# A change to a kernel

A Trainium2 kernel in Tile for eight cores. Each change is traced through the code before it is run; then its result is given, and at the end why.

## The inputs

From the reference program:

~~~python
kernel_name = 'mk_rec_standalone_d1_rec_r8_745814'
_drawn_inputs = setup_float32
def setup_float32(seed: int=0):
    np.random.seed(seed)
    _w = jnp.asarray
    def _rec_inputs():
        import jax
        import jax.numpy as jnp
        _rk = jax.random.key(0)
        r_x0 = -0.000292821 + 1.00034 * jax.random.normal(jax.random.fold_in(_rk, 1), (512, 32, 64), jnp.float32)
        return r_x0
    r_x0 = _rec_inputs()
    def _L0_rec_setup():
        import jax, jax.numpy as jnp
        import numpy as np
        B, M, D = (256, 32, 64)
        SIZES = (128, 128, 128)
        def _cin(x0, Ws, bs):
            h = x0
            outs = []
            n = len(Ws)
            for i in range(n):
                H = h.shape[1]
                Wk = Ws[i].reshape(Ws[i].shape[0], H, M)
                xk = jax.nn.relu(jnp.einsum('bhd,bmd,ohm->bod', h, x0, Wk) + bs[i][None, :, None])
                if i != n - 1:
                    half = xk.shape[1] // 2
                    outs.append(xk[:, :half])
                    h = xk[:, half:]
                else:
                    outs.append(xk)
            return jnp.concatenate([o.sum(axis=-1) for o in outs], axis=1)
        key = jax.random.key(0)
        ks = jax.random.split(key, 7)
        x0 = jax.random.normal(ks[0], (B, M, D), dtype=jnp.float32)
        inp = {'x0': x0}
        prev = M
        for i, s in enumerate(SIZES):
            inp[f'W{i + 1}'] = jax.random.normal(ks[1 + 2 * i], (s, prev * M), dtype=jnp.float32) * 0.05
            inp[f'b{i + 1}'] = jnp.zeros((s,), dtype=jnp.float32)
            prev = s // 2 if i != len(SIZES) - 1 else s
        return inp
    _L0_rec_all = _L0_rec_setup()
    _L0_rec_in = {k: v for k, v in _L0_rec_all.items() if k in ('W1', 'b1', 'W2', 'b2', 'W3', 'b3')}
    del _L0_rec_all
    return {'r_x0': r_x0, 'L0_rec_W1': _L0_rec_in['W1'], 'L0_rec_b1': _L0_rec_in['b1'], 'L0_rec_W2': _L0_rec_in['W2'], 'L0_rec_b2': _L0_rec_in['b2'], 'L0_rec_W3': _L0_rec_in['W3'], 'L0_rec_b3': _L0_rec_in['b3']}
def setup_float32(seed=0):
    import zlib
    import numpy as np
    out = dict(_drawn_inputs(seed))
    spreads = {'L0_rec_b1': (0.0, 0.34), 'L0_rec_b2': (0.0, 0.398), 'L0_rec_b3': (0.0, 0.358)}
    factors = {}
    for name, (base, spread) in spreads.items():
        noise = np.random.default_rng([zlib.crc32(name.encode()), seed]).standard_normal(out[name].shape)
        drawn = base * np.exp(spread * noise) if base else spread * noise
        out[name] = jnp.asarray(drawn.astype(out[name].dtype))
    for name, factor in factors.items():
        out[name] = (out[name] * factor).astype(out[name].dtype)
    return out
def setup_inputs():
    return {k: jnp.asarray(v).astype(jnp.bfloat16) for k, v in setup_float32(0).items()}
~~~

## The kernel

This version passes the check below.

~~~python
import concourse.bass as bass
from concourse import mybir
from concourse.masks import make_identity
BF = mybir.dt.bfloat16
F32 = mybir.dt.float32
ALU = mybir.AluOpType
ACT = mybir.ActivationFunctionType
AX = mybir.AxisListType
NCH = 8
CW = 512
def input_shard_spec():
    cores = ("core_a", "core_b", "hbm")
    return {"r_x0": (cores, None, None), "L0_rec_W2": (cores, None), "L0_rec_W3": (cores, None)}
def view(t, off, dims):
    base = t[:]
    return bass.AP(base.tensor, base.offset + off, [list(base.ap[0])] + [list(d) for d in dims])
def kernel(tc, ins, outs):
    nc = tc.nc
    with (
        tc.sbuf_pool(name="const", bufs=1) as cp,
        tc.sbuf_pool(name="bp", bufs=4) as bp,
        tc.sbuf_pool(name="b1p", bufs=3) as b1p,
        tc.sbuf_pool(name="zp", bufs=9) as zp,
        tc.sbuf_pool(name="zgp", bufs=10) as zgp,
        tc.sbuf_pool(name="ap", bufs=3) as ap_,
        tc.psum_pool(name="psb", bufs=8) as psb,
        tc.tile_pool(name="dram", bufs=1, space=bass.MemoryType.DRAM) as dp,
        tc.manual_schedule(),
        nc.allow_low_precision(reason="bf16 operands; sums are fp32 inside, stored at output precision"),
    ):
        body(tc, nc, ins, outs, cp, bp, b1p, zp, zgp, ap_, psb, dp)
def body(tc, nc, ins, outs, cp, bp, b1p, zp, zgp, ap_, psb, dp):
    x, out = ins["r_x0"], outs[0]
    W1, W2, W3 = ins["L0_rec_W1"], ins["L0_rec_W2"], ins["L0_rec_W3"]
    xt = x[:, :, :].rearrange("b m d -> m b d")
    xm = dp.tile([48, 4096], BF, name="xm")
    b01 = [cp.tile([128, 4, CW], BF, name=f"b01_{c}") for c in range(2)]
    xr01 = cp.tile([32, 2, CW], BF, name="xr01")
    xr0 = cp.tile([128, 2, CW], BF, name="xr0")
    xr1 = cp.tile([128, 2, CW], BF, name="xr1")
    zr01 = cp.tile([128, 2, CW], BF, name="zr01")
    zr = cp.tile([128, 2, CW], BF, name="zr")
    w1 = cp.tile([128, 32, 32], BF, name="w1")
    wq = [cp.tile([64, 1024], BF, name=f"wq{i}") for i in range(2)]
    wmine = [cp.tile([128, 256], BF, name=f"wmine{i}") for i in range(2)]
    wall = [cp.tile([128, 8, 256], BF, name=f"wall{i}") for i in range(2)]
    every = [cp.tile([48, 8, 256], BF, name="every0"), cp.tile([16, 8, 256], BF, name="every1")]
    fins = [cp.tile([48, 256], BF, name="fin0"), cp.tile([16, 256], BF, name="fin1")]
    braw = cp.tile([128, 3], BF, name="braw")
    bias = cp.tile([128, 3], F32, name="bias")
    ident = cp.tile([128, 128], BF, name="ident")
    id2 = cp.tile([128, 64], BF, name="id2")
    E = cp.tile([128, 4, 128], BF, name="E")
    S = cp.tile([128, 4, 128], BF, name="S")
    xs = cp.tile([128, 2, CW], BF, name="xs")
    warm = cp.tile([128, CW], BF, name="warm")
    wx = cp.tile([128, 49, 48], BF, name="wx")
    V = cp.tile([128, 20, 32], BF, name="V")
    w1T = cp.tile([128, 5, 128], BF, name="w1T")
    w3c = cp.tile([128, 16, 128], BF, name="w3c")
    acc12 = cp.tile([128, 64], BF, name="acc12")
    acc3 = cp.tile([128, 64], BF, name="acc3")
    xmf = xm[:, :]
    def bd(v, d=64):
        return v.rearrange("m (b d) -> m b d", d=64)
    def xrows(row, dims, lo, n):
        return bass.AP(xmf.tensor, xmf.offset + row * 4096 + lo, [list(d) for d in dims] + [[1, n]])
    A2 = [None] * NCH
    A3 = [None] * NCH
    S12 = [None] * NCH
    B = [None] * NCH
    B1 = [None] * NCH
    P1 = [None] * NCH
    P2 = [None] * NCH
    Z1 = [None] * NCH
    Z2 = [None] * NCH
    Z3 = [None] * NCH
    def stage_x(lo, hi):
        b = slice(lo // 64, hi // 64)
        nc.sync.dma_start(out=bd(xm[0:32, lo:hi]), in_=xt[:, b])
        nc.sync.dma_start(out=bd(xm[32:48, lo:hi]), in_=xt[0:16, b])
    def load_l1(c, last=nc.sync):
        lo = c * CW
        b1 = b1p.tile([128, 4, CW], BF, name="b1")
        for t, (row, step) in enumerate(((0, 0), (1, 4), (1, 0), (3, 4))):
            (nc.sync if t < 3 else last).dma_start(
                out=b1[:, t], in_=xrows(row, [[step * 4096, 4], [4096, 32]], lo, CW)
            )
        B1[c] = b1
    def load_b(c, k=0, n=16):
        lo = c * CW
        if B[c] is None:
            B[c] = bp.tile([128, 16, CW], BF, name="b")
        step = min(n, 8)
        for k0 in range(k, k + n, step):
            for j in range(2):
                nc.sync.dma_start(
                    out=B[c][64 * j : 64 * j + 64, k0 : k0 + step],
                    in_=xrows(16 * j + k0, [[0, 64], [4096, step]], lo, CW),
                )
    sel = {}
    def sel_mm(c, ks):
        for k in ks:
            p = psb.tile([128, CW], F32, name="pb")
            nc.tensor.matmul(p[:], E[:, k], xs[:, c], start=True, stop=True)
            sel[c, k] = p
    def sel_cp(c, ks):
        for k in ks:
            nc.scalar.copy(out=B[c][:, k], in_=sel.pop((c, k))[:])
    def sel_b(c, ks):
        for k in ks:
            sel_mm(c, (k,))
            sel_cp(c, (k,))
    def rem_mm(c, g, zz):
        P1[c] = psb.tile([128, CW], F32, name="pb")
        rs = slice(32 * g, 32 * g + 32)
        nc.tensor.matmul(P1[c][:], w1T[rs, 4], zz, start=True, stop=False, tile_position=(32 * g, 0))
    def rem01(c, eng):
        eng.tensor_tensor(
            out=zr01[0:32, c], in0=xs[0:32, c], in1=xr01[:, c], op=ALU.mult
        )
    def load_xr(q, c, n):
        for xr, row in ((xr0, 0), (xr1, 16)):
            nc.sync.dma_start(out=xr[0 : 32 * n, q], in_=xrows(row, [[CW, n], [4096, 32]], c * CW, CW))
    def rem(q, n):
        nc.vector.tensor_tensor(
            out=zr[0 : 32 * n, q], in0=xr0[0 : 32 * n, q], in1=xr1[0 : 32 * n, q], op=ALU.mult
        )
    def rem_mms(q, c, n):
        for g in range(n):
            rem_mm(c + g, g, zr[32 * g : 32 * g + 32, q])
    def z1(c):
        z, b1 = zp.tile([128, 4, CW], BF, name="z"), B1[c]
        nc.vector.tensor_tensor(out=z[:, 0:3], in0=b1[:, 0:3], in1=b1[:, 1:4], op=ALU.mult)
        nc.vector.tensor_tensor(out=z[:, 3], in0=b1[:, 3], in1=b1[:, 0], op=ALU.mult)
        Z1[c] = z
    def l1(c, late=None):
        l1_mm(c, late)
        l1_act(c)
    def l1_mm(c, late=None):
        if late is not None:
            P1[c] = psb.tile([128, CW], F32, name="pb")
        p = P1[c]
        for i, t in enumerate(range(4)):
            nc.tensor.matmul(p[:], w1T[:, t], Z1[c][:, t], start=late is not None and i == 0, stop=late is None and i == 3)
        if late is not None:
            nc.tensor.matmul(p[:], w1T[:, 4], late, start=False, stop=True)
    def l1_act(c):
        p = P1[c]
        a2 = ap_.tile([128, CW], BF, name="a2")
        nc.scalar.activation(a2[0:64], p[64:128], ACT.Relu, bias=bias[64:128, 0:1])
        nc.scalar.activation(a2[64:128], p[64:128], ACT.Relu, bias=bias[64:128, 0:1])
        A2[c] = a2
    def s1(c):
        s12 = ap_.tile([128, CW], BF, name="s12")
        nc.scalar.activation(s12[0:64], P1[c][0:64], ACT.Relu, bias=bias[0:64, 0:1])
        S12[c] = s12
    def prod_v(c, a, ks):
        n, k = len(ks), ks[0]
        z = zp.tile([128, 4, CW], BF, name="z")
        nc.vector.tensor_tensor(
            out=z[:, 0:n], in0=a[:].unsqueeze(1).broadcast_to([128, n, CW]), in1=B[c][:, k : k + n], op=ALU.mult
        )
        return [(k + i, z[:, i]) for i in range(n)]
    def prod_g(c, a, k):
        zg = zgp.tile([128, CW], BF, name="zg")
        nc.gpsimd.tensor_tensor(out=zg[:], in0=a[:], in1=B[c][:, k], op=ALU.mult)
        return [(k, zg[:])]
    def prods(c, a, npool, low=False, mid={}):
        zs, zd = [], []
        kp = range(0, npool) if low else range(16 - npool, 16)
        lo, hi = (npool, 16) if low else (0, 16 - npool)
        for k in kp:
            zs += prod_g(c, a, k)
        for i, k in enumerate(range(lo, hi, 4)):
            zd += prod_v(c, a, range(k, min(k + 4, hi)))
            if i in mid:
                mid[i]()
        return zd + zs
    def macs(p, w, zz, between):
        for i, (k, z) in enumerate(zz):
            nc.tensor.matmul(p[:], wcols(w, k), z, start=i == 0, stop=i == 15)
            if i in between:
                between[i]()
    def l2(c, between={}, s=True):
        p = psb.tile([128, CW], F32, name="pb")
        P2[c] = p
        macs(p, 0, Z2[c], between)
        a3 = ap_.tile([128, CW], BF, name="a3")
        nc.scalar.activation(a3[0:64], p[64:128], ACT.Relu, bias=bias[64:128, 1:2])
        nc.scalar.activation(a3[64:128], p[64:128], ACT.Relu, bias=bias[64:128, 1:2])
        A3[c] = a3
        if s:
            s2(c)
    def s2(c):
        nc.scalar.activation(S12[c][64:128], P2[c][0:64], ACT.Relu, bias=bias[0:64, 1:2])
    def l3(c, between={}):
        p = psb.tile([128, CW], F32, name="pb")
        macs(p, 1, Z3[c], between)
        r = ap_.tile([128, CW], BF, name="r3")
        for b in range(8):
            nc.scalar.activation(
                r[:, 64 * b : 64 * b + 64], p[:, 64 * b : 64 * b + 64], ACT.Relu,
                bias=bias[:, 2:3], accum_out=acc3[:, 8 * c + b : 8 * c + b + 1],
            )
    def red(c):
        nc.vector.tensor_reduce(
            out=acc12[:, 8 * c : 8 * c + 8], in_=S12[c][:].rearrange("p (b d) -> p b d", d=64), axis=AX.X, op=ALU.add
        )
    def load_w(i, hq):
        W = (W2, W3)[i][:, :]
        nc.sync.dma_start(
            out=wq[i][32 * hq : 32 * hq + 32, 0:1023],
            in_=bass.AP(W.tensor, W.offset + 1024 * hq, [[1, 2], [2048, 16], [1, 1023]]),
        )
    def turn_w(i):
        for j in range(2):
            nc.vector.transpose(
                out=wmine[i][64 * j : 64 * j + 64].rearrange("p (o k s) -> p k s o", o=16, s=2),
                in_=view(wq[i], 16 * j, [[2, 8], [32, 32]]),
            )
    def send_w(cc, i):
        inc = cc.remote_dma_broadcast_einops(
            wall[i][:], wmine[i][:], remote_sem=cc.sems[2 + i], repeat="R p f -> S p R f"
        )
        cc.wait_inc(cc.sems[2 + i], inc, acquire=[wall[i][:]])
    def wcols(w, k):
        return wall[w][:].rearrange("p r f -> p (r f)")[:, k : k + 16 * 127 + 1 : 16]
    nc.sync.dma_start(out=bd(xs[0:32, 0]), in_=xt[:, 0:8])
    load_w(0, 0)
    load_w(0, 1)
    nc.sync.dma_start(out=bd(xs[0:32, 1]), in_=xt[:, 8:16])
    nc.scalar.preload_act_table(ACT.Relu)
    nc.sync.dma_start(out=bd(xm[0:32, 0:1024]), in_=xt[:, 0:16])
    for h in range(2):
        xr = xr01[16 * h : 16 * h + 16].rearrange("m c n -> m (c n)")
        nc.sync.dma_start(out=bd(xr), in_=xt[16 - 16 * h : 32 - 16 * h, 0:16])
    for i, n in enumerate(("L0_rec_b1", "L0_rec_b2", "L0_rec_b3")):
        nc.sync.dma_start(out=braw[:, i : i + 1], in_=ins[n][:].unsqueeze(1))
    nc.vector.memset(warm[:], 0.0)
    nc.vector.memset(xs[32:64], 0.0)
    nc.vector.memset(xs[64:128], 0.0)
    nc.vector.memset(S[:], 0.0)
    nc.gpsimd.memset(ident[:], 0.0)
    make_identity(nc, ident[:], nomemset=True)
    nc.gpsimd.memset(E[:], 0.0)
    nc.gpsimd.dma_start(out=w1[:], in_=W1[:, :])
    pw = psb.tile([128, CW], F32, name="pb")
    for _ in range(6):
        nc.tensor.matmul(pw[:], warm[:, 0:128], warm[:], start=True, stop=True)
    nc.vector.tensor_reduce(
        out=id2[:, 0:32], in_=ident[:].rearrange("p (r c) -> p c r", r=4), axis=AX.X, op=ALU.add
    )
    nc.vector.tensor_copy(out=id2[:, 32:64], in_=id2[:, 0:32])
    idb = id2[0:32, :]
    for t, (step, g) in enumerate(((1, 0), (2, 4))):
        nc.vector.tensor_copy(
            out=S[0:32, t:4:2].rearrange("p t (g i) -> p t g i", g=4),
            in_=bass.AP(idb.tensor, idb.offset + t, [list(idb.ap[0]), [step, 2], [g, 4], [1, 32]]),
        )
    turn_w(0)
    for c in range(2):
        nc.scalar.copy(out=zr01[32:64, c], in_=warm[32:64, :])
        nc.scalar.copy(out=zr01[64:128, c], in_=warm[64:128, :])
    shared = [every[0][:], every[1][:], wall[0][:], wall[1][:]]
    with tc.collective(replica_groups=[list(range(8))], shared_outs=shared, sems=4) as cc:
        src = ident[0:32, :]
        src = bass.AP(src.tensor, src.offset, [list(src.ap[0]), [1, 4], [16, 2], [0, 64]])
        nc.gpsimd.tensor_copy(out=E[0:32].rearrange("p k (j h) -> p k j h", j=2), in_=src)
        send_w(cc, 0)
        nc.gpsimd.tensor_copy(out=wx[:, 0:32, 32:48], in_=w1[:, :, 0:16])
        load_b(0, 4, 4)
        load_b(0, 8, 4)
        load_b(0, 12, 4)
        load_w(1, 0)
        load_w(1, 1)
        load_b(1, 8, 4)
        load_b(1, 12, 4)
        load_b(1, 4, 4)
        stage_x(1024, 2048)
        load_l1(2)
        load_xr(0, 2, 2)
        load_b(2)
        load_l1(3)
        load_b(3, 0, 8)
        stage_x(2048, 4096)
        load_b(3, 8, 8)
        ps = []
        for c in range(2):
            for t in range(4):
                p = psb.tile([128, CW], F32, name="pb")
                nc.tensor.matmul(p[:], S[:, t], xs[:, c], start=True, stop=True)
                ps.append(p)
        for t in range(4):
            nc.scalar.copy(out=b01[0][:, t], in_=ps[t][:])
        nc.scalar.copy(out=b01[1][:, 0], in_=ps[4][:])
        B1[0], B1[1] = b01
        nc.vector.tensor_copy(out=wx[:, 0:32, 0:32], in_=w1[:])
        nc.vector.tensor_copy(out=wx[:, 32:48, 0:32], in_=w1[:, 0:16, :])
        nc.vector.tensor_copy(out=wx[:, 32:48, 32:33], in_=w1[:, 0:16, 0:1])
        nc.vector.tensor_copy(out=wx[:, 32, 33:48], in_=w1[:, 0, 1:16])
        for t0, step, off, s0 in ((0, 384, 0, 1), (128, 128, 49, 0)):
            nc.vector.tensor_tensor(
                out=view(V, t0, [[step, 2], [32, 4], [1, 32]]),
                in0=view(wx, off + s0, [[2, 2], [4, 4], [49, 32]]),
                in1=view(wx, off + 48 * s0, [[96, 2], [192, 4], [49, 32]]),
                op=ALU.add,
            )
        nc.vector.tensor_copy(out=V[:, 4, :], in_=view(wx, 49, [[49, 32]]))
        nc.vector.tensor_copy(out=V[:, 16:20, :], in_=view(wx, 16, [[0, 4], [49, 32]]))
        z = zp.tile([128, 4, CW], BF, name="z")
        rem01(0, nc.gpsimd)
        rem01(1, nc.gpsimd)
        for t in range(4):
            nc.vector.tensor_tensor(out=z[:, t], in0=b01[0][:, t], in1=b01[0][:, (t + 1) % 4], op=ALU.mult)
        Z1[0] = z
        nc.vector.tensor_copy(out=bias[:], in_=braw[:])
        pt = psb.tile([128, 1024], BF, name="pb")
        for t in range(5):
            nc.tensor.transpose(
                pt[:, 128 * t : 128 * t + 128], V[:, 4 * t : 4 * t + 4, :].rearrange("p s i -> p (s i)"), ident[:]
            )
        nc.scalar.copy(out=w1T[:], in_=pt[:, 0:640].rearrange("p (t o) -> p t o", o=128))
        nc.scalar.copy(out=b01[1][:, 2], in_=ps[6][:])
        nc.vector.tensor_copy(out=b01[1][:, 1], in_=ps[5][:])
        nc.vector.tensor_copy(out=b01[1][:, 3], in_=ps[7][:])
        z1(1)
        sel_b(0, (0, 1))
        l1(0, late=zr01[:, 0])
        sel_b(0, (2, 3))
        sel_mm(1, (0, 1, 2))
        sel_cp(1, (0,))
        l1_mm(1, late=zr01[:, 1])
        l1_act(1)
        sel_cp(1, (1, 2))
        zP = [prod_g(0, A2[0], k) for k in (0, 1, 14, 15)]
        zB = prod_v(0, A2[0], range(4, 8))
        zC = prod_v(0, A2[0], range(8, 12))
        zA = prod_v(0, A2[0], (2, 3))
        zD = prod_v(0, A2[0], (12, 13))
        Z2[0] = zB + zP[0] + zC + zP[1] + zA + zD + zP[2] + zP[3]
        l2(0, {3: lambda: sel_b(1, (3,))}, s=False)
        s1(0)
        turn_w(1)
        zP = prod_g(1, A2[1], 13) + prod_g(1, A2[1], 14)
        send_w(cc, 1)
        zP += prod_g(1, A2[1], 15)
        zA = prod_v(1, A2[1], range(0, 4))
        zC = prod_v(1, A2[1], range(8, 12))
        zD = prod_v(1, A2[1], range(12, 13))
        zQ = sum((prod_g(0, A3[0], k) for k in range(12, 16)), [])
        zB = prod_v(1, A2[1], range(4, 8))
        Z2[1] = zA + zC + zD + zP + zB
        z3A = prod_v(0, A3[0], range(0, 4))
        l2(1, s=False)
        s2(0)
        s1(1)
        s2(1)
        z1(2)
        rem(0, 2)
        z3B = prod_v(0, A3[0], range(4, 8))
        z3C = prod_v(0, A3[0], range(8, 12))
        Z3[0] = z3A + z3B + z3C + zQ
        l3(0, {3: lambda: (rem_mms(0, 2, 2), l1(2))})
        s1(2)
        Z3[1] = prods(1, A3[1], 4)
        Z2[2] = prods(2, A2[2], 4, mid={0: lambda: z1(3)})
        l3(1, {11: lambda: l1(3)})
        l2(2)
        s1(3)
        red(0)
        red(1)
        load_l1(4)
        load_xr(1, 4, 4)
        load_b(4)
        Z2[3] = prods(3, A2[3], 4, low=True)
        z1(4)
        load_l1(5)
        l2(3)
        load_b(5)
        Z3[2] = prods(2, A3[2], 4, mid={0: lambda: rem(1, 4)})
        l3(2, {7: lambda: (rem_mms(1, 4, 4), l1(4))})
        s1(4)
        red(2)
        Z3[3] = prods(3, A3[3], 4)
        z1(5)
        l3(3, {11: lambda: l1(5)})
        s1(5)
        red(3)
        Z2[4] = prods(4, A2[4], 4, low=True)
        load_l1(6)
        l2(4)
        load_b(6)
        Z2[5] = prods(5, A2[5], 4, low=True)
        z1(6)
        load_l1(7)
        def fin_half(i, lo, n, which):
            pf = psb.tile([128, 1024], BF, name="pb")
            nc.tensor.transpose(pf[0:n, 0:128], (acc12, acc3)[which][:, lo : lo + n], ident[:])
            nc.vector.tensor_copy(out=fins[i][:, 128 * which : 128 * which + 128], in_=pf[0:n, 0:128])
        def last_l3(c):
            r = ap_.tile([128, CW], BF, name="r3")
            for lo, n in ((0, 256), (256, 128), (384, 64), (448, 64)):
                p = psb.tile([128, 256], F32, name="pb")
                for i, (k, z) in enumerate(Z3[c]):
                    nc.tensor.matmul(p[:, 0:n], w3c[:, k], z[:, lo : lo + n], start=i == 0, stop=i == 15)
                col = 8 * c + lo // 64
                if lo != 384:
                    for b in range(n // 64):
                        nc.scalar.activation(
                            r[:, lo + 64 * b : lo + 64 * b + 64], p[:, 64 * b : 64 * b + 64], ACT.Relu,
                            bias=bias[:, 2:3], accum_out=acc3[:, col + b : col + b + 1],
                        )
                else:
                    nc.vector.tensor_scalar(
                        out=r[:, lo : lo + n], in0=p[:, 0:n], scalar1=bias[:, 2:3], scalar2=0.0, op0=ALU.add, op1=ALU.max
                    )
                    nc.vector.tensor_reduce(
                        out=acc3[:, col : col + 1], in_=r[:, lo : lo + n].rearrange("p (b d) -> p b d", d=64),
                        axis=AX.X, op=ALU.add,
                    )
                if lo == 0:
                    fin_half(1, 48, 16, 0)
        def send(cc, i):
            inc = cc.remote_dma_broadcast_einops(
                every[i][:], fins[i][:], remote_sem=cc.sems[i], repeat="R p f -> S p R f"
            )
            cc.wait_inc(cc.sems[i], inc, acquire=[every[i][:]])
        def store(i, lo, n):
            nc.sync.dma_start(out=out[:, :].rearrange("(r p) f -> p r f", r=8)[lo : lo + n], in_=every[i][:])
        def period(p, between=None):
            Z3[p - 1] = prods(p - 1, A3[p - 1], 4)
            l2(p, {7: lambda: l1(p + 1)} if p + 1 < NCH else {})
            if p + 1 < NCH:
                s1(p + 1)
            if p == NCH - 1:
                between()
            if p + 1 < NCH:
                Z2[p + 1] = prods(p + 1, A2[p + 1], 4, low=True)
            if p + 2 < NCH:
                z1(p + 2)
            red(p - 1)
            if p + 2 < NCH:
                load_b(p + 2)
            if p < NCH - 1:
                w3copy(range(8 * (p - 5), 8 * (p - 5) + 4))
            l3(p - 1)
            if p < NCH - 1:
                w3copy(range(8 * (p - 5) + 4, 8 * (p - 5) + 8))
        def w3copy(ks):
            nc.scalar.copy(
                out=w3c[:, ks[0] : ks[0] + len(ks)],
                in_=view(wall[1], ks[0], [[1, len(ks)], [16, 128]]),
            )
        for p in range(5, NCH - 1):
            period(p)
        def early():
            fin_half(0, 0, 48, 0)
            fin_half(0, 0, 48, 1)
            send(cc, 0)
            store(0, 0, 48)
        period(NCH - 1, early)
        Z3[7] = prods(7, A3[7], 3)
        red(7)
        last_l3(7)
        fin_half(1, 48, 16, 1)
        send(cc, 1)
        store(1, 48, 16)
~~~

## The check

Each version is built for the chip and then run in the instruction-level simulator with its race detector on. The run must end, and the outputs must be finite and agree with the reference within bounds. A version can fail by a data race, a semaphore race, a deadlock, NaN or inf, wrong values, a read of memory that it has not written, or a refusal by the build. The simulator fills memory that was never written with NaN and refuses most reads of bytes that still belong to an earlier tile. Tile gives a tile its slot at its first write; tiles of one tag take their slots in the order in which the code first writes them, while other ready work may be reordered; a deadlock over slots is found when the kernel is built. The race detector takes semaphore waits and drains, with what follows from them, as order. Queue order serves between TensorE's matmuls and transposes, except in the row-tile case below; on another engine it does not order a compute instruction's write after an earlier compute instruction's read, whatever the distance. It also counts as data races, when nothing orders them, two engines on one PSUM bank and 32-partition quadrant, reads included; two matmuls from different row tiles of one tiling mode into one bank and quadrant; and two Pool instructions in which different Q7 cores both read or both write the same 16 partitions, the cores being counted from each operand's start partition. A wait on an engine's compute instruction covers its earlier compute instructions. Most reads of SBUF or PSUM bytes last written under another tensor's name are refused, padding included.

## Change 1, to the kernel above

~~~diff
--- before.py
+++ after.py
@@ -235,8 +235,8 @@
     for h in range(2):
         xr = xr01[16 * h : 16 * h + 16].rearrange("m c n -> m (c n)")
         nc.sync.dma_start(out=bd(xr), in_=xt[16 - 16 * h : 32 - 16 * h, 0:16])
-    for i, n in enumerate(("L0_rec_b1", "L0_rec_b2", "L0_rec_b3")):
-        nc.sync.dma_start(out=braw[:, i : i + 1], in_=ins[n][:].unsqueeze(1))
+    nc.sync.dma_start(out=braw[:, 0:1], in_=ins["L0_rec_b1"][:].unsqueeze(1))
+    stage_x(1024, 2048)
     nc.vector.memset(warm[:], 0.0)
     nc.vector.memset(xs[32:64], 0.0)
     nc.vector.memset(xs[64:128], 0.0)
@@ -272,12 +272,13 @@
         load_b(0, 4, 4)
         load_b(0, 8, 4)
         load_b(0, 12, 4)
+        for i, n in enumerate(("L0_rec_b2", "L0_rec_b3")):
+            nc.sync.dma_start(out=braw[:, i + 1 : i + 2], in_=ins[n][:].unsqueeze(1))
         load_w(1, 0)
         load_w(1, 1)
         load_b(1, 8, 4)
         load_b(1, 12, 4)
         load_b(1, 4, 4)
-        stage_x(1024, 2048)
         load_l1(2)
         load_xr(0, 2, 2)
         load_b(2)
@@ -314,7 +315,7 @@
         for t in range(4):
             nc.vector.tensor_tensor(out=z[:, t], in0=b01[0][:, t], in1=b01[0][:, (t + 1) % 4], op=ALU.mult)
         Z1[0] = z
-        nc.vector.tensor_copy(out=bias[:], in_=braw[:])
+        nc.vector.tensor_copy(out=bias[:, 0:1], in_=braw[:, 0:1])
         pt = psb.tile([128, 1024], BF, name="pb")
         for t in range(5):
             nc.tensor.transpose(
@@ -338,6 +339,7 @@
         zC = prod_v(0, A2[0], range(8, 12))
         zA = prod_v(0, A2[0], (2, 3))
         zD = prod_v(0, A2[0], (12, 13))
+        nc.vector.tensor_copy(out=bias[:, 1:3], in_=braw[:, 1:3])
         Z2[0] = zB + zP[0] + zC + zP[1] + zA + zD + zP[2] + zP[3]
         l2(0, {3: lambda: sel_b(1, (3,))}, s=False)
         s1(0)
@@ -349,19 +351,19 @@
         zC = prod_v(1, A2[1], range(8, 12))
         zD = prod_v(1, A2[1], range(12, 13))
         zQ = sum((prod_g(0, A3[0], k) for k in range(12, 16)), [])
-        zB = prod_v(1, A2[1], range(4, 8))
-        Z2[1] = zA + zC + zD + zP + zB
+        zB = prod_v(1, A2[1], (4, 5)) + prod_v(1, A2[1], (6, 7))
+        Z2[1] = zA + zC + zD + zP[0:2] + zB + zP[2:3]
         z3A = prod_v(0, A3[0], range(0, 4))
         l2(1, s=False)
         s2(0)
         s1(1)
         s2(1)
+        z3B = prod_v(0, A3[0], range(4, 8))
+        z3C = prod_v(0, A3[0], range(8, 12))
         z1(2)
         rem(0, 2)
-        z3B = prod_v(0, A3[0], range(4, 8))
-        z3C = prod_v(0, A3[0], range(8, 12))
         Z3[0] = z3A + z3B + z3C + zQ
-        l3(0, {3: lambda: (rem_mms(0, 2, 2), l1(2))})
+        l3(0, {11: lambda: (rem_mms(0, 2, 2), l1(2))})
         s1(2)
         Z3[1] = prods(1, A3[1], 4)
         Z2[2] = prods(2, A2[2], 4, mid={0: lambda: z1(3)})
~~~

### Trace

1. The hunks, in order.
 - Hunk 1: only `L0_rec_b1` goes into `braw[:, 0:1]` early, and `stage_x(1024, 2048)` moves up to the preamble (DRAM tile `xm`, columns 1024 to 2047, rows 0 to 47).
 - Hunk 2: b2 and b3 are loaded into `braw[:, 1:2]` and `braw[:, 2:3]` after `load_b(0, 12, 4)`; the old `stage_x` call goes.
 - Hunk 3: the cast to `bias` covers column 0 only.
 - Hunk 4: a second cast fills `bias[:, 1:3]` after `zD` of chunk 0.
 - Hunk 5: `zB` of chunk 1 becomes two `z` tiles of two products. `Z2[1]` is reordered. `z3B` and `z3C` go before `z1(2)` and `rem(0, 2)`. The insertion in `l3(0)` moves from index 3 to index 11.

2. `stage_x` moved. Is any read of `xm` now ahead of its write? The readers of columns 1024 to 2047 are `load_l1(2)`, `load_l1(3)`, `load_xr(0, 2, 2)`, `load_b(2)` and `load_b(3, ...)`, all written after both the old and the new place. `load_b(0, ...)` and `load_b(1, ...)` read columns 0 to 1023 and rows 4 to 15 and 20 to 31, written by `xm[0:32, 0:1024]`, which still precedes `stage_x` and is disjoint from it in columns. Two DMAs on one queue are not ordered by the queue, the Trainium skill's DMA page says. The order needed is write before read of one tile; both accesses name `xm`, so the dependency is tracked as before. `xt`, `bd` and `stage_x` are defined above the call. No read is left uncovered.

3. `braw`. Column 0 is written by the first DMA; `bias[:, 0:1]` reads only it. For i = 0 the loop writes `braw[:, 1:2]` from b2, for i = 1 `braw[:, 2:3]` from b3. The later copy reads `braw[:, 1:3]`, two columns both written under that name. These DMAs wait on nothing from compute, since no earlier access touches their bytes. The sync queue ahead of them holds loads that wait only for earlier DMAs. So the DVE copy cannot be in a cycle with them.

4. `bias`. Does a reader of column 1 or 2 come before the second cast? `l1_act(0)` and `l1_act(1)` read `bias[64:128, 0:1]`. `l2(0)` reads `bias[64:128, 1:2]` and is written after the cast; `s2(0)` and `l3(0)` come later still. `s1` uses column 0. The second cast writes bytes 4 to 11 of each partition while ACT may read bytes 0 to 3, so those accesses are disjoint; a tracker that works by whole tile would only add a wait on `l1_act(1)`, which depends on nothing behind the cast on DVE. Each column gets the right vector: index 1 is b2 and index 2 is b3.

5. `zB` split. `prod_v(1, A2[1], (4, 5))` has n = 2, k = 4: it writes `z[:, 0:2]` from `B[1][:, 4:6]` and returns indices 4 and 5. The second call returns 6 and 7. Only written columns of each tile are read. B[1] planes 4 to 7 come from `load_b(1, 4, 4)`. Operands are SBUF bf16 tensors starting at partition 0, so there is no quadrant mismatch.

6. `Z2[1]`: indices 0-3, 8-11, 12, then zP[0:2] = 13, 14, then 4-7, then zP[2:3] = 15. That is 4+4+1+2+4+1 = 16 entries, each k once. `start` falls at i = 0 and `stop` at i = 15, and `wcols(w, k)` follows k, so the sum is the same.

7. Slots of tag `z`, bufs = 9. Does the extra tile make a slot cycle? The first writes now run: 1 Z1[0], 2 Z1[1], 3 to 6 zB, zC, zA, zD of chunk 0, 7 zA, 8 zC, 9 zD of chunk 1, 10 and 11 the two halves of zB, 12 z3A, 13 z3B, 14 z3C, 15 z1(2), 16 to 18 Z3[1], 19 Z2[2] first, 20 z1(3), 21 and 22 the rest of Z2[2], 23 to 25 Z2[3], 26 z1(4).
 - Tile 10 needs tile 1, read by `l1(0)`; tile 11 needs tile 2, read by `l1_mm(1)`. Both are ahead of `l2(1)` on PE.
 - Tiles 12 to 15 need tiles 3 to 6, all read in `l2(0)`, which waits for nothing beyond tile 6.
 - Tiles 16 to 20 need tiles 7 to 11, read in `l2(1)`, whose last inputs are tile 11 and Pool product 15.
 - Tiles 21 to 23 need z3A, z3B, z3C, read in `l3(0)`; tile 24 needs tile 15, read by `l1(2)` inside `l3(0)`.
 - Tiles 25 and 26 need 16 and 17, read in `l3(1)`, which needs z1(3) as tile 20.
 Each wanted release lies behind instructions whose inputs are earlier on DVE. From tile 16 on the relative sequence is that of the old code, so from tile 25 on distances of nine are unchanged.

8. `l3(0)` insertion. Index 11 follows entries z3A, z3B, z3C, four each; the remaining four are `zQ`. `rem_mms(0, 2, 2)` needs `zr` from `rem(0, 2)` and `l1(2)` needs z1(2), which now come after z3C on DVE, matching the PE order. With index 3 they would also have been reachable, as z3B and z3C do not wait on `l3(0)`. No cycle.

9. PSUM at index 11: `p` is open in one bank, P1[2] and P1[3] take two further slots in the same allocation order as before, since nothing else allocates `pb` between indices 3 and 11. The two row tiles (rows 0 and 32) write separate banks, and `first_mm` clears only its own bank by the Trainium skill's PSUM page, so the open sum of `l3(0)` survives.

10. Other rings. `zg` (bufs 10) keeps its Pool order; zQ's fourth tile, the eleventh, needs the first, read in `l2(0)`. `a2`, `a3`, `s12` keep their order. `b1` for chunk 2 is released by z1(2), slightly later, and only `load_l1(5)` needs it, far below.

11. Weighing: the riskiest new access is `bias[:, 1:3]` read by the ReLU of `l2(0)`; the cast is written ahead of `l2(0)` and its DMA precedes it. The slot sum in step 7 closes the deadlock question. No fault was found, so a pass is expected.

Verdict before the run: it passes the check (chance of passing: 93 in 100).

### Result

The version passed the check.

## Why change 1 passed

A near version read memory that it had not written, or went out of bounds:

~~~text
concourse.bass_interp.WorkerFailure: Worker process crashed during simulation: 1 (exit code 1), 3 (exit code 1), 4 (exit code 1), 5 (exit code 1), 6 (exit code 1), 7 (exit code 1), 8 (exit code 1)
Worker 1 raised RuntimeError: Attempt to read data for sbuf tensor bias_139 (id: 25) accessed memory that's uninitialized
(The other workers' errors are in this exception's `raised`, and on stderr.)
~~~

From that version to this one:

~~~diff
--- before.py
+++ after.py
@@ -340,9 +340,9 @@
         zA = prod_v(0, A2[0], (2, 3))
         zD = prod_v(0, A2[0], (12, 13))
+        nc.vector.tensor_copy(out=bias[:, 1:3], in_=braw[:, 1:3])
         Z2[0] = zB + zP[0] + zC + zP[1] + zA + zD + zP[2] + zP[3]
         l2(0, {3: lambda: sel_b(1, (3,))}, s=False)
         s1(0)
         turn_w(1)
-        nc.vector.tensor_copy(out=bias[:, 1:3], in_=braw[:, 1:3])
         zP = prod_g(1, A2[1], 13) + prod_g(1, A2[1], 14)
         send_w(cc, 1)
~~~

The place that could most easily have broken is the second cast, `nc.vector.tensor_copy(out=bias[:, 1:3], in_=braw[:, 1:3])`. Before the change a single cast filled all three columns of `bias` before any activation. Now columns 1 and 2 are filled later, and `l2(0, ...)` reads column 1 first, in `bias=bias[64:128, 1:2]` of the two writes to `a3`.

Tile derives its waits from the accesses in the order in which the code writes them. A read placed after the cast waits for it; a read placed before it has no writer to wait for. Here the cast stands ahead of `l2(0, ...)`, and both loads into `braw[:, 1:3]` stand ahead of the cast.

The near version had the same cast after `turn_w(1)`, so below `l2(0, ...)` and `s1(0)`. Its message names tensor `bias_139` as uninitialized. It does not name the reading instruction; the ReLU of `l2(0)` is likely the one, since `l1_act` and `s1` read only column 0, which was already cast. Moving that one line up is the only difference between the two versions.

The trace in hindsight. The forecast was right. Step 4 decided it: it asked whether a reader of column 1 or 2 precedes the cast, and named `l2(0)` as the first such reader, which is where the near version most likely failed. Step 10 holds in "zQ's fourth tile, the eleventh": four tiles for chunk 0 and three for chunk 1 come first, so zQ's fourth is the eleventh, 4+3+4 = 11; its wait on the first, read in `l2(0)`, holds too. The recount of step 7 also holds: z1(4) is tile 26 and needs tile 17. The pass settles the doubts over slots and the moved `stage_x` for the check; a chip run is not run.

To carry over. When one initialising write of a tile is split and part of it moved later, list every reader of the moved columns in written order and check that the first one comes after the new write.
